# A change to a kernel

A Trainium2 kernel in Tile. Each change is traced through the code before it is run; then its result is given, and at the end why.

## The inputs

From the reference program:

~~~python
kernel_name = 'mk_decoder_preln_d1_seqx_r4_e81e9e'
~~~

The reference program's inputs, by name, type and shape:

~~~text
x: float32 [16, 256, 256]
ctx_1024: float32 [16, 256, 256]
L0_attn_W_qkv: float32 [16, 256, 48]
L0_attn_W_out: float32 [16, 16, 256]
L0_xattn_ifgate_w: float32 [16, 768]
L0_xattn_ifgate_b: float32 [16]
L0_xattn_outnorm_w: float32 [256]
L0_ffn_router_w: float32 [256, 8]
L0_ffn_router_b: float32 [8]
L0_ffn_expert_up: float32 [8, 1024, 256]
L0_ffn_expert_down: float32 [8, 256, 1024]
~~~

## The kernel

This version passes the check below. Parts that the changes do not touch are left out, as marked.

~~~python
import math
from contextlib import ExitStack
import numpy as np
import concourse.bass as bass
import concourse.tile as tile
from concourse import mybir
from concourse.bass_utils import run_bass_kernel_spmd
from concourse.masks import make_identity
from concourse._compat import with_exitstack
F32 = mybir.dt.float32
I32 = mybir.dt.int32
SP, PE, ACT = mybir.EngineType.SP, mybir.EngineType.PE, mybir.EngineType.Activation
AF = mybir.ActivationFunctionType
ALU = mybir.AluOpType
AX = mybir.AxisListType
PSUM = bass.MemoryType.PSUM
P = 128
B, S, D = 16, 256, 256
NA, HA = 16, 16
NQ = NA // 4
NX, HX = 8, 32
E, FF = 8, 1024
SC = S // P
DC = D // P
FC = FF // P
GB = 8
UB = 4
TB = 256
HP = 32
PB = 3
UT = UB * SC
EARLY = 2
SUB = TB // P
REGION = B * S
TOKENS = B * S
ROW = D + E + 1
def halves(u):
    return (2 * u * UB * S - E * (P - 1)) // P + 1
HALF = [halves(1)]
PAIR = [(halves(2) - HALF[0] - E) // 2]
PAIR.append((halves(3) - HALF[0] - 2 * PAIR[0] - E) // 2)
PAIR.append((halves(4) - HALF[0] - 2 * sum(PAIR) - E) // 2)
HALF.append((2 * TOKENS + E * (P - 1)) // P - HALF[0] - 2 * sum(PAIR))
FIRST = HALF[0]
SECOND = FIRST + PAIR[0]
THIRD = SECOND + PAIR[1]
NBLK = THIRD + PAIR[2] + HALF[1]
GAP = 12
UPS = 3
AHEAD = 4
CAP = 15.0
LN_EPS = 1e-5
NORM_EPS = 1e-6
BACKEND_EPS = 5e-5
@with_exitstack
def decoder_layer(
    ctx: ExitStack,
# ... lines 58 to 70 left out
):
    nc = tc.nc
    const = ctx.enter_context(tc.tile_pool(name="const", bufs=1))
    xpool = ctx.enter_context(tc.tile_pool(name="x", bufs=1))
    dram = ctx.enter_context(tc.tile_pool(name="dram", bufs=1, space=bass.MemoryType.DRAM))
    nc.scalar.preload_act_table_set("natural_log_exp_and_others")
    xs = []
    for g in range(B // GB):
        xg = xpool.tile([P, GB, SC, ROW], F32, tag=f"x{g}", name=f"x{g}")
        xs.append(xg)
    def load(b):
        nc.sync.dma_start(out=xs[b // GB][:, b % GB, :, :D], in_=x[b].rearrange("(c p) d -> p c d", p=P))
    def xtile(b, c):
        return xs[b // GB][:, b % GB, c, :D]
    ident = const.tile([P, P], F32, name="ident")
    make_identity(nc, ident)
    ones = const.tile([P, P], F32, name="ones")
    nc.gpsimd.memset(ones, 1.0)
    earlier = const.tile([P, P], F32, name="earlier")
    nc.gpsimd.affine_select(
        out=earlier, in_=ones, compare_op=ALU.is_ge, fill=0.0, base=-1, pattern=[[1, P]], channel_multiplier=-1
    )
    mask_a = const.tile([P, SC, P], F32, name="mask_a")
    nc.gpsimd.memset(mask_a, 0.0)
    nc.gpsimd.affine_select(
        out=mask_a, in_=mask_a, compare_op=ALU.is_ge, fill=1e10, base=0,
        pattern=[[0, SC], [-1, P]], channel_multiplier=1,
    )
    gain = const.tile([P, D], F32, name="gain")
    wrout_sb = const.tile([P, DC, E], F32, name="wrout_sb")
    brout_sb = const.tile([P, E], F32, name="brout_sb")
    def counted(shape, pattern, base, by_partition, name):
        i = const.tile(shape, I32, name=f"{name}_i")
        nc.gpsimd.iota(i, pattern=pattern, base=base, channel_multiplier=by_partition)
        f = const.tile(shape, F32, name=name)
        nc.gpsimd.tensor_copy(f, i)
        return f
    regions = counted([P, E], [[REGION, E]], 0, 0, "regions")
    numbers = counted([P, SUB, E], [[P, SUB], [0, E]], 0, 1, "numbers")
# ... lines 110 to 112 left out
    token = counted([P, B * SC], [[P, B * SC]], 0, 1, "token")
    for g in range(B // GB):
        nc.gpsimd.tensor_copy(
            xs[g][:, :, :, D + E].rearrange("p b c -> p (b c)"), token[:, g * GB * SC : (g + 1) * GB * SC]
        )
    table = dram.tile([E * REGION + TB, ROW], F32, tag="table", name="table")
    acc = dram.tile([TOKENS + TB, D], F32, tag="acc", name="acc")
    free = const.tile([P, E], F32, name="free")
    nc.vector.tensor_copy(free, regions)
    given = const.tile([P, E], F32, name="given")
    nc.vector.memset(given, 0.0)
    def statistics(b, mv, rstd):
        for c in range(SC):
            st = lstm.tile([P, 6], F32, tag="st", name="st", bufs=4)
            nc.vector.bn_stats(st, xtile(b, c))
            nc.vector.bn_aggr(mv[:, c, :], st)
        nc.vector.tensor_scalar(rstd, mv[:, :, 1], LN_EPS, None, ALU.add)
        nc.scalar.activation(rstd, rstd, AF.Ln)
        nc.scalar.activation(rstd, rstd, AF.Exp, scale=-0.5)
    def normalized(xn, b, mv, rstd, engine=nc.gpsimd):
        for c in range(SC):
            engine.tensor_scalar(
                xn[:, c, :], xtile(b, c), mv[:, c, 0:1], rstd[:, c : c + 1], ALU.subtract, ALU.mult
            )
    def transposed(pool, src):
        ps = pool.tile([P, DC, S], F32, tag="t", name="ps_t")
        for dc in range(DC):
            for c in range(SC):
                nc.tensor.transpose(ps[:, dc, c * P : (c + 1) * P], src(c, dc), ident)
        return ps
    mixers = ExitStack()
    lstm = mixers.enter_context(tc.tile_pool(name="lstm", bufs=2))
    ps_t = ctx.enter_context(tc.tile_pool(name="ps_t", bufs=2, space=PSUM))
    attention = ExitStack()
    ps_p = attention.enter_context(tc.tile_pool(name="ps_p", bufs=3, space=PSUM))
    singles = []
    def bank(shape, name):
        if singles:
            return singles[0].tile(shape, F32, tag="s", name=name)
        ps = ps_p.tile([P, 2, 512], F32, tag="s", name=name)[:, 0, : math.prod(shape[1:])]
        if len(shape) == 3:
            return ps.rearrange("p (a b) -> p a b", a=shape[1])
        if len(shape) == 4:
            return ps.rearrange("p (a b c) -> p a b c", a=shape[1], b=shape[2])
        return ps
    def four(name):
        if singles:
            tiles = [singles[0].tile([P, 3 * P], F32, tag="s", name=name) for _ in range(4)]
            return tiles, [(slice(h, h + 1), t[:, None, :]) for h, t in enumerate(tiles)]
        pairs_ = [ps_p.tile([P, 2, 512], F32, tag="s", name=name)[:, :, : 3 * P] for _ in range(2)]
        return [p[:, h, :] for p in pairs_ for h in range(2)], [
            (slice(2 * j, 2 * j + 2), p) for j, p in enumerate(pairs_)
        ]
    att = attention.enter_context(tc.tile_pool(name="att", bufs=2, side="right"))
    big = attention.enter_context(tc.tile_pool(name="big", bufs=1, side="right"))
    extra = const.tile([P, 1], F32, name="extra")
    nc.vector.tensor_reduce(extra, ident.rearrange("p (g h) -> p g h", h=HP)[:, :, HA], AX.X, ALU.add)
    ks = []
    for i in range(2):
        kt = big.tile([P, NQ, S], F32, tag=f"kt{i}", name=f"kt{i}")
        nc.vector.tensor_copy(kt.rearrange("p q s -> p (q s)"), extra.to_broadcast([P, NQ * S]))
        ks.append(kt)
    wqk_in = lstm.tile([P, DC, 2 * NA * HA], F32, tag="mb", name="wqk_in")
    wv_sb = big.tile([P, DC, NA * HA], F32, tag="wv_sb", name="wv_sb")
    wout_sb = lstm.tile([P, 2, D], F32, tag="xn", name="wout_sb", bufs=3)
# ... lines 178 to 187 left out
    wqk_sb = big.tile([P, DC, NA, 2, HA], F32, tag="wqk_sb", name="wqk_sb")
# ... lines 189 to 194 left out
    for i in range(2):
        v = big.tile([P, SC, NA, HP], F32, tag=f"v{i}", name=f"v{i}")
# ... lines 197 to 199 left out
    for i in range(2):
        m = big.tile([P, SC, HP], F32, tag=f"mxs{i}", name=f"mxs{i}")
        nc.gpsimd.memset(m, 0.0)
        mxs.append(m)
    wq = const.tile([P, SC, NA], F32, name="wq")
    def output_sums():
        ps = ps_t.tile([P, D], F32, tag="t", name="ps_wsum")
        for c in range(2):
            nc.tensor.matmul(ps, lhsT=ones, rhs=wout_sb[:, c, :], start=c == 0, stop=c == 1)
        own = const.tile([P, P // NA], F32, name="own")
        nc.vector.tensor_reduce(own, ident.rearrange("p (i l) -> p i l", l=NA), AX.X, ALU.add)
        for c in range(SC):
            wsel = big.tile([P, NA, P // NA], F32, tag="wsel", name="wsel")
# ... lines 213 to 216 left out
            nc.vector.tensor_reduce(wq[:, c, :], wsel, AX.X, ALU.add)
    def step(f, *args):
        return lambda: f(*args)
    seq, quads = {}, {}
    def start1(b):
        mv = lstm.tile([P, SC, 2], F32, tag="mv1", name="mv1")
        rstd = lstm.tile([P, SC], F32, tag="rstd1", name="rstd1")
        statistics(b, mv, rstd)
        xn = lstm.tile([P, SC, D], F32, tag="xn", name="xn", bufs=3)
        normalized(xn, b, mv, rstd, nc.gpsimd if b else nc.vector)
        seq[b] = {"xn": xn}
    def turn1(b):
        xn = seq[b]["xn"]
        ps = transposed(ps_t, lambda c, dc: xn[:, c, dc * P : (dc + 1) * P])
        xnt = att.tile([P, DC, S], F32, tag="xnt", name="xnt", bufs=1)
        nc.scalar.copy(xnt, ps)
        seq[b]["xnt"] = xnt
    def project(b, half):
        xnt = seq[b]["xnt"]
        if half == 0:
            seq[b]["qt"] = att.tile([P, NQ, S], F32, tag="qt", name="qt")
        ps = ps_t.tile([P, 2, S], F32, tag="t", name="ps_qk")
# ... lines 239 to 248 left out
        part = slice(2 * half, 2 * half + 2)
# ... lines 250 to 255 left out
    def project_v(b):
        xnt = seq[b]["xnt"]
        ps = ps_t.tile([P, SC, D], F32, tag="t", name="ps_v")
        for c in range(SC):
            for dc in range(DC):
                nc.tensor.matmul(
                    ps[:, c, :], lhsT=xnt[:, dc, c * P : (c + 1) * P], rhs=wv_sb[:, dc, :],
                    start=dc == 0, stop=dc == DC - 1,
                )
        nc.scalar.copy(vs[b % 2][:, :, :, :HA], ps.rearrange("p c (n h) -> p c n h", n=NA))
    def rows(h):
        return slice(HP * h, HP * h + HP)
    def diagonals(p):
        for block in (p[:, :, :P], p[:, :, S:]):
            nc.gpsimd.affine_select(
                out=block, in_=block, compare_op=ALU.is_ge, fill=0.0, base=0,
                pattern=[[0, 4], [1, P]], channel_multiplier=-1,
            )
    def maxima(k):
        b, quad = divmod(k, NQ)
        qt, kt, mx = seq[b]["qt"], ks[b % 2], mxs[k % 2]
        ps = [ps_p.tile([P, 2, 512], F32, tag="s", name="ps_s") for _ in range(2)]
        def channels(h):
            return slice(HP * h, HP * h + HA)
# ... lines 280 to 289 left out
        less = att.tile([P, 4, SC, P], F32, tag="less", name="less", bufs=1)
        off = att.tile([P, 4], F32, tag="off", name="off")
# ... lines 292 to 300 left out
        rowed = att.tile([P, SC, HP], F32, tag="rowed", name="rowed")
# ... lines 302 to 309 left out
    def weights(k):
        b, quad = divmod(k, NQ)
        kt, qt = ks[b % 2], seq[b]["qt"]
        p = att.tile([P, 4, 3 * P], F32, tag="p", name="p", bufs=PB)
        quads[k]["p"] = p
        ps, parts_ = four("ps_st")
        for h in range(4):
            nc.tensor.matmul(
                ps[h][:, :S], lhsT=kt[rows(h), quad, :P], rhs=qt[rows(h), quad, :], start=True, stop=True
            )
        for h in range(4):
            nc.tensor.matmul(
                ps[h][:, S:], lhsT=kt[rows(h), quad, P:], rhs=qt[rows(h), quad, P:], start=True, stop=True
            )
        for part, x_ in parts_:
            nc.scalar.activation(p[:, part, :], x_, AF.Exp, scale=1.0 / math.sqrt(HA))
        diagonals(p)
    def values(k):
        b, quad = divmod(k, NQ)
        p, v = quads[k]["p"], vs[b % 2]
        if quad == 0:
            seq[b]["avt"] = att.tile([P, NQ, S], F32, tag="avt", name="avt", bufs=1)
        pa = ps_t.tile([P, S], F32, tag="t", name="ps_av")
        for h in range(4):
            nc.tensor.matmul(
                pa[rows(h), :], lhsT=v[:, 0, 4 * quad + h, :], rhs=p[:, h, :S], start=True, stop=False,
                tile_position=(0, HP * h), skip_group_check=True,
            )
        for h in range(4):
            nc.tensor.matmul(
                pa[rows(h), P:], lhsT=v[:, 1, 4 * quad + h, :], rhs=p[:, h, S:], start=False, stop=True,
                tile_position=(0, HP * h), skip_group_check=True,
            )
        nc.scalar.copy(seq[b]["avt"][:, quad, :], pa)
        del quads[k]
    def by_token(b):
        avt = seq[b]["avt"]
        for c in range(SC):
            ps = ps_t.tile([P, NA, HP], F32, tag="t", name="ps_o")
# ... lines 349 to 353 left out
            rs = att.tile([P, NA], F32, tag="rs", name="rs")
            nc.vector.reciprocal(rs, ps[:, :, HA])
            nc.vector.tensor_tensor(rs, rs, wq[:, c, :], ALU.mult)
            nc.vector.tensor_tensor(
                avs[b // GB][:, c, :, b % GB, :].rearrange("p h n -> p n h"),
                ps[:, :, :HA], rs[:, :, None].to_broadcast([P, NA, HA]), ALU.mult,
            )
        del seq[b]
    def reorder(g):
        outs = {}
        def gather(c, h0):
            if h0 == 0:
                outs[c] = lstm.tile([P, P, HA], F32, tag="mb", name="o")
            ps = bank([P, P, 4], "ps_r")
            for h in range(4):
                nc.tensor.transpose(
                    ps[:, :, h], avs[g][:, c, h0 + h, :, :].rearrange("p b n -> p (b n)"), ident
                )
            nc.scalar.copy(outs[c][:, :, h0 : h0 + 4], ps)
        def spread(c, i0, sc):
            ps = bank([P, 4, GB, NA], "ps_x")
            for i in range(4):
                nc.tensor.transpose(
                    ps[:, i].rearrange("p b n -> p (b n)"),
                    outs[c][:, (i0 + i) * NA + sc * 8 :, :][:, :8, :].rearrange("p l h -> p (l h)"),
                    ident,
                )
            at = c * 8 + i0
            dst = xs[g][:, :, sc, :D].rearrange("p b (n i) -> p b n i", i=NA)[:, :, :, at : at + 4]
            nc.vector.tensor_tensor(dst, ps.rearrange("p i b n -> p b n i"), dst, ALU.add)
        gathers = [step(gather, c, h0) for c in range(SC) for h0 in range(0, HA, 4)]
        spreads = [step(spread, c, i0, sc) for c in range(SC) for i0 in (0, 4) for sc in range(SC)]
        return gathers, spreads
    wg = lstm.tile([P, 2 * DC, 2, HP], F32, tag="wg", name="wg", bufs=1)
    nc.gpsimd.memset(wg, 0.0)
    wg_in = lstm.tile([P, 3 * DC, 2 * NX], F32, tag="wg_in", name="wg_in", bufs=1)
    nc.sync.dma_start(out=wg_in, in_=wgate)
# ... lines 391 to 394 left out
    bg = lstm.tile([P, 2], F32, tag="bg", name="bg", bufs=1)
    nc.gpsimd.memset(bg, 0.0)
    for j in range(UB):
        nc.sync.dma_start(out=bg[HP * j : HP * j + NX, :], in_=bgate.rearrange("(i n) -> n i", i=2))
    nc.vector.tensor_scalar(bg, bg, 2.0 / CAP, None, ALU.mult)
    less_cap = lstm.tile([P, 1], F32, tag="less_cap", name="less_cap", bufs=1)
    nc.gpsimd.memset(less_cap, -CAP)
    sumcol = lstm.tile([P, HP], F32, tag="sumcol", name="sumcol", bufs=1)
    nc.gpsimd.memset(sumcol, 0.0)
    nc.gpsimd.memset(sumcol[:, :1], 1.0)
    mix, unit = {}, {}
    def load2(b):
        cin = lstm.tile([P, SC, D], F32, tag="cin", name="cin", bufs=UB + 2)
        nc.sync.dma_start(out=cin, in_=cx[b].rearrange("(c p) d -> p c d", p=P))
        mix.setdefault(b, {})["cin"] = cin
    def quick(b):
        return nc.vector if b >= GB else nc.gpsimd
    def start2(b):
        mv = lstm.tile([P, SC, 2], F32, tag="mv2", name="mv2")
        rstd = lstm.tile([P, SC], F32, tag="rstd2", name="rstd2")
        statistics(b, mv, rstd)
        xn = lstm.tile([P, SC, D], F32, tag="xn", name="xn2", bufs=3)
        normalized(xn, b, mv, rstd, quick(b))
        mix.setdefault(b, {})["xn"] = xn
    def turn2(b):
        m = mix[b]
        m["qt"] = lstm.tile([P, DC, S], F32, tag="qt2", name="qt2", bufs=UB + 1)
        m["ct"] = lstm.tile([P, DC, S], F32, tag="ct2", name="ct2", bufs=UB + 1)
        ps = transposed(ps_t, lambda c, dc: m["cin"][:, c, dc * P : (dc + 1) * P])
        nc.vector.tensor_copy(m["ct"], ps)
        ps = transposed(ps_t, lambda c, dc: m["xn"][:, c, dc * P : (dc + 1) * P])
        nc.scalar.copy(m["qt"], ps)
    def gates(u):
        pg = ps_t.tile([P, 2, S], F32, tag="t", name="ps_g")
        for i in range(2):
            for k in range(2 * DC):
                for j in range(UB):
                    m = mix[u * UB + j]
                    nc.tensor.matmul(
                        pg[rows(j), i, :], lhsT=wg[:, k, i, :], rhs=m["qt" if k < DC else "ct"][:, k % DC, :],
                        start=k == 0, stop=k == 2 * DC - 1, tile_position=(0, HP * j), skip_group_check=True,
                    )
        r = lstm.tile([P, 2, S], F32, tag="r", name="r", bufs=1)
# ... lines 438 to 444 left out
        cs = lstm.tile([P, S], F32, tag="cs", name="cs", bufs=1)
        nc.vector.tensor_tensor_scan(cs, ones[:, :1].to_broadcast([P, S]), nl, 0.0, ALU.mult, ALU.add)
        a = lstm.tile([P, S], F32, tag="a", name="a", bufs=1)
        nc.vector.scalar_tensor_tensor(a, r[:, 0, :], -2.0 * CAP, cs, ALU.mult, ALU.add)
        mm = lstm.tile([P, S], F32, tag="mm", name="mm", bufs=1)
        nc.vector.tensor_tensor_scan(mm, a, a, -3.0e38, ALU.max, ALU.max)
        unit[u] = a, cs, mm
    def gates_out(u):
        a, cs, mm = unit[u]
        scratch = dram.tile([UB, NX, S], F32, tag=f"mm{u}", name=f"mm{u}")
        for j in range(UB):
            nc.sync.dma_start(out=scratch[j], in_=mm[HP * j : HP * j + NX, :])
        nc.vector.tensor_tensor(cs, cs, mm, ALU.subtract)
        unit[u] = a, cs, scratch
    def gates_by_token(u):
        a, cs, scratch = unit[u]
        ps = ps_t.tile([P, 2, SC, P], F32, tag="t", name="ps_g2")
        for i, rowed in enumerate((a, cs)):
            for c in range(SC):
                nc.tensor.transpose(ps[:, i, c, :], rowed[:, c * P : (c + 1) * P], ident)
        at = lstm.tile([P, SC, UB, NX], F32, tag="at", name="at")
        em = lstm.tile([P, SC, UB, NX], F32, tag="em", name="em")
        ps = ps.rearrange("p i c (j h) -> p i c j h", h=HP)[:, :, :, :, :NX]
        nc.vector.tensor_copy(at, ps[:, 0])
        nc.scalar.activation(em, ps[:, 1], AF.Exp, bias=less_cap[:, 0:1])
        nc.vector.tensor_scalar(em, em, BACKEND_EPS, None, ALU.add)
        unit[u] = at, em, scratch
    def maxima2(b):
        mb = lstm.tile([P, NX, S], F32, tag="mb", name="mb")
        nc.sync.dma_start(out=mb, in_=unit[b // UB][2][b % UB].partition_broadcast(P))
        mix[b]["mb"] = mb
        mix[b]["d"], mix[b]["ht"] = {}, {}
    def decay(b, dc):
        at, mb = unit[b // UB][0], mix[b]["mb"]
        d = lstm.tile([P, 4, 3 * P], F32, tag="d", name="d", bufs=PB)
        for h in range(4):
            n = 4 * dc + h
            j = b % UB
            nc.scalar.activation(d[:, h, :S], mb[:, n, :], AF.Exp, bias=at[:, 0, j, n : n + 1], scale=-1.0)
            nc.scalar.activation(d[:, h, S:], mb[:, n, P:], AF.Exp, bias=at[:, 1, j, n : n + 1], scale=-1.0)
        diagonals(d)
        mix[b]["d"][dc] = d
    def scores2(b, dc):
        m, d = mix[b], mix[b]["d"][dc]
        ps, parts_ = four("ps_sc")
        for h in range(4):
            nc.tensor.matmul(
                ps[h][:, :S], lhsT=m["ct"][rows(h), dc, :P], rhs=m["qt"][rows(h), dc, :], start=True, stop=True
            )
        for h in range(4):
            nc.tensor.matmul(
                ps[h][:, S:], lhsT=m["ct"][rows(h), dc, P:], rhs=m["qt"][rows(h), dc, P:],
                start=True, stop=True,
            )
        for part, p in parts_:
            nc.vector.scalar_tensor_tensor(
                d[:, part, :], p, 1.0 / math.sqrt(HX), d[:, part, :], ALU.mult, ALU.mult
            )
    def values2(b, dc):
        m = mix[b]
        cin, d = m["cin"], m["d"].pop(dc)
        m["ht"][dc] = lstm.tile([P, 2, S], F32, tag="ht", name="ht", bufs=3)
        ps = ps_t.tile([P, 2, S], F32, tag="t", name="ps_h")
        for i in range(2):
            for c in range(SC):
                for h in range(4):
                    n = 4 * dc + h
                    nc.tensor.matmul(
                        ps[rows(h), i, c * P :],
                        lhsT=cin[:, c, n * HX : (n + 1) * HX] if i == 0 else sumcol,
                        rhs=d[:, h, :S] if c == 0 else d[:, h, S:],
                        start=c == 0, stop=c == SC - 1, tile_position=(0, HP * h), skip_group_check=True,
                    )
        nc.scalar.copy(m["ht"][dc], ps)
    def finish(b):
        m, ht = mix[b], mix[b]["ht"]
        em = unit[b // UB][1]
        pd = ps_t.tile([P, SC, DC, P], F32, tag="t", name="ps_d")
        ps = ps_t.tile([P, SC, DC, P], F32, tag="t", name="ps_hn")
# ... lines 524 to 529 left out
        den = lstm.tile(shape, F32, tag="den", name="den")
# ... lines 531 to 537 left out
        sq = lstm.tile([P, SC * NX, HX], F32, tag="sq", name="sq", bufs=1)
        nc.scalar.activation(sq, flat, AF.Square)
        g = lstm.tile([P, SC * NX], F32, tag="g", name="g")
# ... lines 541 to 554 left out
    def layer3(b):
        u, j = divmod(b, UB)
        if j == 0:
            routed[u] = {
                "mv": lstm.tile([P, UT, 2], F32, tag="mv3", name="mv3"),
                "rstd": lstm.tile([P, UT], F32, tag="rstd3", name="rstd3"),
                "logit": lstm.tile([P, UT, E], F32, tag="logit", name="logit", bufs=1),
            }
        r, part = routed[u], slice(SC * j, SC * j + SC)
# ... lines 564 to 567 left out
        for other in added:
            tc.declare_no_dep(i.ins, other, reason="blocks given out before have none of these tokens")
    def scale3(b):
        u, j = divmod(b, UB)
        r = routed[u]
        for c in range(SC):
            i = SC * j + c
            quick(b).tensor_scalar(
                xtile(b, c), xtile(b, c), r["mv"][:, i, 0:1], r["rstd"][:, i : i + 1], ALU.subtract, ALU.mult
            )
    def turn3(b):
        ps = transposed(ps_t, lambda c, dc: xtile(b, c)[:, dc * P : (dc + 1) * P])
        xt = lstm.tile([P, DC, S], F32, tag="sq", name="xt3", bufs=1)
        nc.scalar.copy(xt, ps)
        routed[b // UB]["xt"] = xt
    def logits(b):
        u, j = divmod(b, UB)
        xt = routed[u]["xt"]
        if j == 0:
            routed[u]["rowed"] = lstm.tile([P, 2, S], F32, tag="r", name="rowed", bufs=1)
        ps = ps_t.tile([P, S], F32, tag="t", name="ps_l")
        part = slice(HP * j, HP * j + E)
# ... lines 590 to 595 left out
    def logits_by_token(u):
        rowed, logit = routed[u]["rowed"], routed[u]["logit"]
        ps = ps_t.tile([P, SC, P], F32, tag="t", name="ps_lt")
        for c in range(SC):
            nc.tensor.transpose(ps[:, c, :], rowed[:, 0, c * P : (c + 1) * P], ident)
        for c in range(SC):
            nc.vector.tensor_tensor(
                logit.rearrange("p (j c) e -> p c j e", c=SC)[:, c],
                ps[:, c, :].rearrange("p (j r) -> p j r", r=HP)[:, :, :E],
                brout_sb[:, None, :].to_broadcast([P, UB, E]), ALU.add,
            )
    def by_tile(t):
        return t[:, :, None].to_broadcast([P, UT, E])
    def by_expert(t):
        return t[:, None, :].to_broadcast([P, UT, E])
    def small(tag, shape=(P, UT, E), bufs=1):
        return lstm.tile(list(shape), F32, tag=tag, name=tag, bufs=bufs)
    def softmax3(u):
        logit = routed[u]["logit"]
        red = small("red", (P, UT))
        nc.vector.tensor_reduce(red, logit, AX.X, ALU.max)
        nc.vector.tensor_tensor(logit, logit, by_tile(red), ALU.subtract)
        nc.scalar.activation(logit, logit, AF.Exp)
    def choose(u):
# ... lines 620 to 625 left out
        chosen = lstm.tile([P, 2, UT, E], F32, tag="chosen", name="chosen", bufs=1)
# ... lines 627 to 647 left out
    def count(u):
        r = routed[u]
        ps = ps_t.tile([P, UT + 1, E], F32, tag="t", name="ps_n")
        for k in range(UT):
            nc.tensor.matmul(
                ps[:, k:UT, :].rearrange("p t e -> p (t e)"), lhsT=ones if k else earlier,
                rhs=r["sel"][:, : UT - k, :].rearrange("p t e -> p (t e)"), start=k == 0, stop=k == UT - 1,
                skip_group_check=True,
            )
        nc.tensor.matmul(ps[:, UT, :], lhsT=ones, rhs=r["number"], start=True, stop=True, skip_group_check=True)
        slot = small("slot")
        nc.vector.tensor_tensor(slot, ps[:, :UT, :], by_expert(free), ALU.add)
        nc.vector.tensor_tensor(free, free, ps[:, UT, :], ALU.add)
        mine = lstm.tile([P, 2, UT, E], F32, tag="mine", name="mine", bufs=1)
# ... lines 662 to 664 left out
        place = lstm.tile([P, 2, UT], I32, tag="place", name="place")
        nc.vector.tensor_copy(place, placef)
        r["place"] = place
    def send(place, row):
        i = nc.gpsimd.indirect_dma_start(
            out=table, out_offset=bass.IndirectOffsetOnAxis(ap=place, axis=0), in_=row, in_offset=None,
            bounds_check=E * REGION - 1, oob_is_err=False,
        )
        for other in sent:
            tc.declare_no_dep(i.ins, other, reason="the slots of any two rows differ")
        for other in fetched:
            tc.declare_no_dep(i.ins, other, reason="blocks given out before have no slot that was still free")
        sent.append(i.ins)
    def send_unit(u, c0, c1):
        g, t0 = divmod(u * UT, GB * SC)
        source = xs[g].rearrange("p b c r -> p (b c) r")
        for i in range(c0, c1):
            for k in range(2):
                send(routed[u]["place"][:, k, i : i + 1], source[:, t0 + i, :])
    plans, blk = {}, {}
    def plan(pool, ids, size, last=False):
        n, name = len(ids), f"p{ids[0]}"
        k = size // P
        def tile_(tag, shape, own=False):
            return pool.tile(list(shape), F32, tag=f"{tag}{name if own else ''}", name=tag, bufs=1)
        def count_over(have, cnt, nt):
            over = tile_("over", (P, E, TOKENS // P))[:, :, :nt]
            nc.vector.tensor_tensor(
                over, cnt[:, :, None].to_broadcast([P, E, nt]),
                thresholds[:, None, :nt].to_broadcast([P, E, nt]), ALU.is_gt,
            )
            nc.vector.tensor_reduce(have, over, AX.X, ALU.add)
# ... lines 697 to 702 left out
        if k > 1:
            nc.vector.tensor_scalar(cnt, have, 0.5 - k, float(P) / k, ALU.add, ALU.mult)
            count_over(have, cnt, TOKENS // size)
        end, begin = tile_("end", (P, E)), tile_("begin", (P, E))
        nc.vector.tensor_tensor_scan(end, ones[:, :1].to_broadcast([P, E]), have, 0.0, ALU.mult, ALU.add)
        nc.vector.tensor_tensor(begin, end, have, ALU.subtract)
        shape = [P, n, E]
        one, tmp = tile_("one", shape, True), tile_("tmp", shape, True)
        at = blocks[:, :n, None].to_broadcast(shape)
        nc.vector.tensor_tensor(one, at, begin[:, None, :].to_broadcast(shape), ALU.is_ge)
        nc.vector.tensor_tensor(tmp, at, end[:, None, :].to_broadcast(shape), ALU.is_lt)
        nc.vector.tensor_tensor(one, one, tmp, ALU.mult)
        origin = tile_("origin", (P, E))
        nc.vector.scalar_tensor_tensor(origin, begin, -float(k), given, ALU.mult, ALU.add)
        nc.vector.scalar_tensor_tensor(origin, origin, float(P), regions, ALU.mult, ALU.add)
        which = tile_("which", (P, 2, n), True)
        nc.vector.tensor_tensor(tmp, one, falling[:, None, :].to_broadcast(shape), ALU.mult)
        nc.vector.tensor_reduce(which[:, 0, :], tmp, AX.X, ALU.add)
# ... lines 721 to 729 left out
        nc.vector.tensor_scalar(which[:, 0, :], which[:, 0, :], -1.0, float(E), ALU.mult, ALU.add)
        nc.vector.tensor_scalar(which[:, 0, :], which[:, 0, :], float(E - 1), None, ALU.min)
        whichi = pool.tile([P, 2, n], I32, tag=f"whichi{name}", name="whichi", bufs=1)
        nc.vector.tensor_copy(whichi, which)
        if not last:
            nc.vector.tensor_scalar(end, end, float(n), None, ALU.min)
            nc.vector.tensor_scalar(begin, begin, float(n), None, ALU.min)
            nc.vector.tensor_tensor(end, end, begin, ALU.subtract)
            nc.vector.scalar_tensor_tensor(given, end, float(k), given, ALU.mult, ALU.add)
        for i, b in enumerate(ids):
            plans[b] = one[:, i : i + 1, :], whichi[:1, :, i : i + 1], len(sent)
            blk[b] = {"n": k}
    def mixing(group, slow):
        b0, b1 = group * GB, (group + 1) * GB
        ready = b0 + UB
        u = b0 // UB
        def pause(n):
            return [None] * (n if slow else 0)
        first = [step(load2, b) for b in range(b0, ready)] + [step(start2, b0)]
        for b in range(b0, ready):
            if b + 1 < ready:
                first.append(step(start2, b + 1))
            first.append(step(turn2, b))
        first += [step(gates, u), None, None] + pause(4) + [step(gates_out, u), step(gates_by_token, u), None]
        first += [step(maxima2, b0)] + pause(2)
        units = [[(b, dc) for b in range(v * UB, (v + 1) * UB) for dc in range(DC)] for v in (u, u + 1)]
        gap = [(None, None)] * (GAP if slow else 0)
        halves = units[0] + gap + units[1]
        n, n0 = len(halves), len(units[0]) + len(gap)
        second = {
            0: [(load2, ready), (start2, ready)],
            1: [(load2, ready + 1), (turn2, ready), (start2, ready + 1)],
            2: [(turn2, ready + 1), (start2, ready + 2)],
            4: [(load2, ready + 2), (turn2, ready + 2), (start2, ready + 3)],
            5: [(load2, ready + 3)],
            6: [(turn2, ready + 3), (gates, u + 1)],
        }
        if slow:
            second = {
                0: [(load2, ready)],
                1: [(load2, ready + 1)],
                4: [(load2, ready + 2)],
                6: [(load2, ready + 3)],
                8: [(start2, ready)],
                9: [(turn2, ready), (start2, ready + 1)],
                10: [(turn2, ready + 1), (start2, ready + 2)],
                11: [(turn2, ready + 2), (start2, ready + 3)],
                12: [(turn2, ready + 3)],
                17: [(gates, u + 1)],
            }
        second[n0 - 1] = [(gates_out, u + 1), (gates_by_token, u + 1)]
        end = [(4, finish), (2, values2)] if slow else [(2, values2), (3, finish)]
        lags = ((1, scores2), *end, (5, layer3), (7, scale3), (8, turn3), (9, logits))
        rest, outgoing, part = [], [], 0
        for i in range(n + 16):
            if i < n and halves[i][0] is not None:
                b, dc = halves[i]
                rest.append(step(decay, b, dc))
                if dc == DC - 1 and b + 1 < b1 and b + 1 != ready:
                    rest.append(step(maxima2, b + 1))
            for lag, f in lags:
                if not 0 <= i - lag < n or halves[i - lag][0] is None:
                    continue
                b, dc = halves[i - lag]
                if f in (scores2, values2):
                    rest.append(step(f, b, dc))
                elif dc == DC - 1:
                    rest.append(step(f, b))
                    if f is logits and (b + 1) % UB == 0:
                        v = b // UB
                        rest += pause(1) + [step(logits_by_token, v), step(softmax3, v)] + pause(1)
                        rest += [step(choose, v)] + pause(2) + [step(count, v)] + pause(1)
                        outgoing = [step(send_unit, v, c, c + 1) for c in range(UT)]
            for _ in range(min(2, len(outgoing))):
                rest.append(outgoing.pop(0))
                if not outgoing:
                    rest += [step(f, *args) for f, *args in plans_of[v]]
                    part = part or len(rest)
            rest += [step(*x) for x in second.get(i, [])]
            if i == n0 - 1:
                rest.append(step(maxima2, ready))
        return first, rest[:part], rest[part:]
    avs = {}
    def attend_next(k):
        b, quad = divmod(k, NQ)
        if k < B * NQ:
            maxima(k)
        if b + 1 < B:
            if quad == 0:
                turn1(b + 1)
            elif quad < NQ - 1:
                project(b + 1, quad - 1)
        if 0 <= k - 2 < B * NQ:
            weights(k - 2)
        if 0 <= k - 4 < B * NQ:
            done, part = divmod(k - 4, NQ)
            if done % GB == 0 and part == 0:
                avs[done // GB] = big.tile([P, SC, HA, GB, NA], F32, tag="av", name="av")
            values(k - 4)
        if b + 1 < B and quad == NQ - 1:
            project_v(b + 1)
        if 0 <= k - 4 < B * NQ and part == NQ - 1:
            by_token(done)
        if quad == NQ - 2 and b + 2 < B:
            start1(b + 2)
# ... lines 835 to 841 left out
    nc.vector.tensor_scalar(gain, gain, 1.0, None, ALU.add)
    k0 = GB * NQ + 4
    last = B * NQ + 4
    def take(steps):
        f = steps.pop(0)
        if f is not None:
            f()
    def take_evenly(steps, done, total):
        while steps and (all_steps - len(steps)) * total < all_steps * done:
            take(steps)
    for k in range(k0):
        attend_next(k)
    tail = NBLK - THIRD
    pairs = [THIRD + (2 * i + 1) * tail // (2 * PAIR[2]) for i in range(PAIR[2])]
    rests = [i for i in range(THIRD, NBLK) if i not in pairs]
    late = []
    plans_of = [
        [(lambda: plan(lstm, list(range(FIRST)), P),)],
        [(lambda: plan(moe, list(range(FIRST, SECOND)), TB),)],
        [(lambda: plan(moe, list(range(SECOND, THIRD)), TB),), (lambda: make_pads(),)],
        [
            (lambda: send_pads(),), (lambda: plan(moe, pairs, TB),), (lambda: plan(moe, rests, P, True),),
            (lambda: make_room(),),
        ],
    ]
    gathers, spreads = reorder(0)
    first, rest, end = mixing(0, False)
    steps, kept = gathers + spreads + first + rest, end
    all_steps = len(steps)
    for k in range(k0, last):
        attend_next(k)
        take_evenly(steps, k + 1 - k0, last - k0 - EARLY)
    gathers, spreads = reorder(1)
    for f in gathers:
        f()
    attention.close()
    singles.append(ctx.enter_context(tc.tile_pool(name="ps_s", bufs=6, space=PSUM)))
    moe = ctx.enter_context(tc.tile_pool(name="moe", bufs=2, side="right", reuse_waits="tile"))
    unused = []
    def make_pads():
        pad = moe.tile([P, SUB, ROW], F32, tag="pad", name="pad", bufs=1)
        unused.append(pad)
        nc.gpsimd.memset(pad, 0.0)
        nc.vector.tensor_scalar(pad[:, :, D + E], numbers[:, :, 0], float(TOKENS), None, ALU.add)
        i = nc.sync.dma_start(out=acc[TOKENS:].rearrange("(c p) d -> p c d", p=P), in_=pad[:, :, :D])
        for other in added:
            tc.declare_no_dep(i.ins, other, reason="full blocks have no unused slots")
        i = nc.sync.dma_start(out=table[E * REGION :].rearrange("(c p) d -> p c d", p=P), in_=pad)
        for other in sent + fetched:
            tc.declare_no_dep(i.ins, other, reason="these rows are behind all regions")
    def send_pads():
        ends = moe.tile([P, E], F32, tag="ends", name="ends", bufs=1)
        nc.vector.tensor_scalar(ends, regions, float(REGION), None, ALU.add)
        padf = moe.tile([P, E], F32, tag="padf", name="padf", bufs=1)
        nc.vector.tensor_tensor(padf, numbers[:, 0, :], free, ALU.add)
        beyond = moe.tile([P, E], F32, tag="beyond", name="beyond", bufs=1)
        nc.vector.tensor_tensor(beyond, padf, ends, ALU.is_ge)
        nc.vector.scalar_tensor_tensor(padf, beyond, 1e6, padf, ALU.mult, ALU.add)
        padi = moe.tile([P, E], I32, tag="padi", name="padi", bufs=1)
        nc.vector.tensor_copy(padi, padf)
        for e in range(E):
            send(padi[:, e : e + 1], unused[0][:, 0, :])
    def load_rows(i):
        n = blk[i]["n"]
        s = nc.values_load(plans[i][1][:, 1], engines=[SP], min_val=0, max_val=E * REGION)
        r = moe.tile([P, SUB, ROW], F32, tag="rows", name="rows")
        f = nc.sync.dma_start(out=r[:, :n], in_=table[bass.ds(s, n * P)].rearrange("(c p) d -> p c d", p=P))
        for other in sent[plans[i][2] :]:
            tc.declare_no_dep(f.ins, other, reason="the block's slots were taken when it was given out")
        fetched.append(f.ins)
        blk[i]["r"] = r
    def load_up(i):
        e = nc.values_load(plans[i][1][:, 0], engines=[SP], min_val=0, max_val=E - 1)
        pool = late[0] if i >= THIRD else moe
        up = pool.tile([P, DC, FF], F32, tag="up", name="up", bufs=UPS if pool is moe else AHEAD + 1)
        nc.sync.dma_start(out=up, in_=wup[bass.ds(e, 1)].rearrange("o p c f -> p (o c) f"))
        blk[i].update(up=up, e=e)
    def load_down(i):
        pool = late[0] if i >= THIRD else moe
        down = pool.tile([P, FC, D], F32, tag="down", name="down")
        nc.sync.dma_start(out=down, in_=wdown[bass.ds(blk[i]["e"], 1)].rearrange("o p c d -> p (o c) d"))
        blk[i]["down"] = down
    def turn_block(i):
        m = blk[i]
        n, r = m["n"], m["r"]
        ps = ps_t.tile([P, DC, n * P], F32, tag="t", name="ps_r")
        for dc in range(DC):
            for c in range(n):
                nc.tensor.transpose(ps[:, dc, c * P : (c + 1) * P], r[:, c, dc * P : (dc + 1) * P], ident)
        xt = moe.tile([P, DC, TB], F32, tag="xt", name="xt")
        nc.vector.tensor_copy(xt[:, :, : n * P], ps)
        w = moe.tile([P, SUB, E], F32, tag="w", name="w", bufs=1)
        nc.vector.tensor_tensor(w[:, :n], r[:, :n, D : D + E], plans[i][0].to_broadcast([P, n, E]), ALU.mult)
        wt = moe.tile([P, SUB], F32, tag="wt", name="wt", bufs=6)
        nc.vector.tensor_reduce(wt[:, :n], w[:, :n], AX.X, ALU.add)
        to = moe.tile([P, SUB], I32, tag="to", name="to", bufs=6)
        nc.vector.tensor_copy(to[:, :n], r[:, :n, D + E])
        h = moe.tile([P, FC * TB], F32, tag="h", name="h")
        m.update(xt=xt, wt=wt, to=to, h=h[:, : FC * n * P].rearrange("p (f t) -> p f t", f=FC))
    def up_part(i, part, direct):
        m = blk[i]
        t = m["n"] * P
        k = 2 * TB // t
        ps = bank([P, k, t], "ps_u")
        for j in range(k):
            f = part * k + j
            for dc in range(DC):
                nc.tensor.matmul(
                    ps[:, j, :], lhsT=m["up"][:, dc, f * P : (f + 1) * P], rhs=m["xt"][:, dc, :t],
                    start=dc == 0, stop=dc == DC - 1,
                )
        h = m["h"][:, part * k : (part + 1) * k, :]
        if direct:
            nc.scalar.activation(h, ps, AF.Gelu)
        else:
            nc.vector.tensor_copy(h, ps)
    def gelu_block(i):
        h = blk[i]["h"].rearrange("p f t -> p (f t)")
        nc.scalar.activation(h, h, AF.Gelu)
    def down_part(i, c):
# ... lines 962 to 967 left out
        y = moe.tile([P, D], F32, tag="y", name="y", bufs=4)
        nc.vector.tensor_scalar(y, ps, m["wt"][:, c : c + 1], None, ALU.mult)
        a = nc.gpsimd.indirect_dma_start(
            out=acc, out_offset=bass.IndirectOffsetOnAxis(ap=m["to"][:, c : c + 1], axis=0),
            in_=y, in_offset=None, bounds_check=TOKENS + TB - 1, oob_is_err=True, compute_op=ALU.add,
        )
        if c:
            tc.declare_no_dep(a.ins, added[-1], reason="the tokens of an expert's slots differ")
        added.append(a.ins)
    def make_room():
        mixers.close()
        late.append(ctx.enter_context(tc.tile_pool(name="late", bufs=AHEAD + 1, reuse_waits="tile")))
    first, rest, end = mixing(1, True)
    start = spreads + first
    begin = []
    while kept or start:
        begin += start[:1] + kept[:1]
        start, kept = start[1:], kept[1:]
    parts = [(0, FIRST - 6, begin), (FIRST - 6, SECOND - 3, rest), (SECOND - 3, THIRD - 3, end)]
    def size(i0, i1):
        return sum(1 if i < FIRST else 2 for i in range(i0, i1))
    with tc.manual_schedule(engines={PE, ACT, SP}):
        for i in range(2):
            load_rows(i)
            load_up(i)
        load_down(0)
        for _ in range(2 * (len(spreads) + 3)):
            take(parts[0][2])
        turn_block(0)
        ups = downs = THIRD
        for i in range(NBLK + 1):
            direct = i >= THIRD - 2
            work = []
            if i + 2 < NBLK:
                load_rows(i + 2)
            if i + 2 >= THIRD:
                while ups < min(i + AHEAD + 1, NBLK):
                    load_up(ups)
                    ups += 1
                while downs < min(i + AHEAD, NBLK):
                    load_down(downs)
                    downs += 1
            if i - 1 >= 0 and not blk[i - 1].get("direct"):
                gelu_block(i - 1)
                if i < THIRD - 2:
                    nc.scalar.preload_act_table_set("natural_log_exp_and_others")
            if i < NBLK:
                blk[i]["direct"] = direct
                work += [step(up_part, i, part, direct) for part in range(2 * blk[i]["n"])]
            if i + 2 < THIRD:
                work.append(step(load_up, i + 2))
            if i + 1 < NBLK:
                work.append(step(turn_block, i + 1))
            if i >= 1:
                work += [step(down_part, i - 1, c) for c in range(blk[i - 1]["n"])]
            i0, i1, steps = next((x for x in parts if x[0] <= i < x[1]), (0, 1, []))
            if i == i0:
                all_steps = len(steps)
            for j, f in enumerate(work):
                f()
                if j:
                    over = size(i0, i) * len(work) + size(i, i + 1) * (j + 1)
                    take_evenly(steps, over, size(i0, i1) * len(work))
            if i + 1 < THIRD:
                load_down(i + 1)
    nc.sync.dma_start(out=out.rearrange("b s d -> (b s) d"), in_=acc[:TOKENS])
# ... lines 1034 to 1036 left out
):
# ... lines 1038 to 1055 left out
    arrays = {f"in_{k}": np.ascontiguousarray(v) for k, v in arrays.items()}
    nc = bacc.Bacc("TRN2", target_bir_lowering=False, num_devices=1)
    args = [
        nc.dram_tensor(k, v.shape, mybir.dt.from_np(v.dtype), kind="ExternalInput").ap() for k, v in arrays.items()
    ]
    args.append(nc.dram_tensor("out_x", (B, S, D), F32, kind="ExternalOutput").ap())
    with tile.TileContext(nc) as tc:
        decoder_layer(tc, *args)
    r = run_bass_kernel_spmd(nc, [arrays], core_ids=[0])
    return r.results[0]["out_x"]
~~~

## The check

Each version is built for the chip and then run in the instruction-level simulator with its race detector on. The run must end, and the outputs must be finite and agree with the reference within bounds. A version can fail by a data race, a semaphore race, a deadlock, NaN or inf, wrong values, a read of memory that it has not written, or a refusal by the build. The simulator fills memory that was never written with NaN and refuses most reads of bytes that still belong to an earlier tile. Tile gives a tile its slot at its first write; tiles of one tag take their slots in the order in which the code first writes them, while other ready work may be reordered; a deadlock over slots is found when the kernel is built.

## Change 1, to the kernel above

~~~diff
--- before.py
+++ after.py
@@ -45,7 +45,7 @@
 SECOND = FIRST + PAIR[0]
 THIRD = SECOND + PAIR[1]
 NBLK = THIRD + PAIR[2] + HALF[1]
-GAP = 12
+GAPS = 12, 12
 UPS = 3
 AHEAD = 4
 CAP = 15.0
@@ -407,14 +407,14 @@
         cin = lstm.tile([P, SC, D], F32, tag="cin", name="cin", bufs=UB + 2)
         nc.sync.dma_start(out=cin, in_=cx[b].rearrange("(c p) d -> p c d", p=P))
         mix.setdefault(b, {})["cin"] = cin
-    def quick(b):
-        return nc.vector if b >= GB else nc.gpsimd
+    def quick(b, first=UB):
+        return nc.vector if b >= first else nc.gpsimd
     def start2(b):
         mv = lstm.tile([P, SC, 2], F32, tag="mv2", name="mv2")
         rstd = lstm.tile([P, SC], F32, tag="rstd2", name="rstd2")
         statistics(b, mv, rstd)
         xn = lstm.tile([P, SC, D], F32, tag="xn", name="xn2", bufs=3)
-        normalized(xn, b, mv, rstd, quick(b))
+        normalized(xn, b, mv, rstd, quick(b, GB))
         mix.setdefault(b, {})["xn"] = xn
     def turn2(b):
         m = mix[b]
@@ -739,33 +739,33 @@
         for i, b in enumerate(ids):
             plans[b] = one[:, i : i + 1, :], whichi[:1, :, i : i + 1], len(sent)
             blk[b] = {"n": k}
-    def mixing(group, slow):
+    def mixing(group):
         b0, b1 = group * GB, (group + 1) * GB
         ready = b0 + UB
         u = b0 // UB
-        def pause(n):
-            return [None] * (n if slow else 0)
         first = [step(load2, b) for b in range(b0, ready)] + [step(start2, b0)]
         for b in range(b0, ready):
             if b + 1 < ready:
                 first.append(step(start2, b + 1))
             first.append(step(turn2, b))
-        first += [step(gates, u), None, None] + pause(4) + [step(gates_out, u), step(gates_by_token, u), None]
-        first += [step(maxima2, b0)] + pause(2)
+        first += [step(gates, u), None, None] + [None] * (4 * group) + [step(gates_out, u), step(gates_by_token, u), None]
+        first += [step(maxima2, b0)] + [None] * (2 * group)
         units = [[(b, dc) for b in range(v * UB, (v + 1) * UB) for dc in range(DC)] for v in (u, u + 1)]
-        gap = [(None, None)] * (GAP if slow else 0)
+        gap = [(None, None)] * GAPS[group]
         halves = units[0] + gap + units[1]
         n, n0 = len(halves), len(units[0]) + len(gap)
-        second = {
-            0: [(load2, ready), (start2, ready)],
-            1: [(load2, ready + 1), (turn2, ready), (start2, ready + 1)],
-            2: [(turn2, ready + 1), (start2, ready + 2)],
-            4: [(load2, ready + 2), (turn2, ready + 2), (start2, ready + 3)],
-            5: [(load2, ready + 3)],
-            6: [(turn2, ready + 3), (gates, u + 1)],
-        }
-        if slow:
-            second = {
+        second = [
+            {
+                0: [(load2, ready), (start2, ready)],
+                1: [(load2, ready + 1), (turn2, ready), (start2, ready + 1)],
+                2: [(turn2, ready + 1), (start2, ready + 2)],
+                4: [(load2, ready + 2), (turn2, ready + 2), (start2, ready + 3)],
+                5: [(load2, ready + 3)],
+                6: [(turn2, ready + 3), (gates, u + 1)],
+                8: [(gates_out, u + 1)],
+                n0 - 1: [(gates_by_token, u + 1), (maxima2, ready)],
+            },
+            {
                 0: [(load2, ready)],
                 1: [(load2, ready + 1)],
                 4: [(load2, ready + 2)],
@@ -776,10 +776,10 @@
                 11: [(turn2, ready + 2), (start2, ready + 3)],
                 12: [(turn2, ready + 3)],
                 17: [(gates, u + 1)],
-            }
-        second[n0 - 1] = [(gates_out, u + 1), (gates_by_token, u + 1)]
-        end = [(4, finish), (2, values2)] if slow else [(2, values2), (3, finish)]
-        lags = ((1, scores2), *end, (5, layer3), (7, scale3), (8, turn3), (9, logits))
+                n0 - 1: [(gates_out, u + 1), (gates_by_token, u + 1), (maxima2, ready)],
+            },
+        ][group]
+        lags = ((1, scores2), (4, finish), (2, values2), (5, layer3), (7, scale3), (8, turn3), (9, logits))
         rest, outgoing, part = [], [], 0
         for i in range(n + 16):
             if i < n and halves[i][0] is not None:
@@ -797,18 +797,19 @@
                     rest.append(step(f, b))
                     if f is logits and (b + 1) % UB == 0:
                         v = b // UB
-                        rest += pause(1) + [step(logits_by_token, v), step(softmax3, v)] + pause(1)
-                        rest += [step(choose, v)] + pause(2) + [step(count, v)] + pause(1)
+                        pause = [None] * min(v, 1)
+                        rest += pause + [step(logits_by_token, v), step(softmax3, v)] + pause
+                        rest += [step(choose, v)] + 2 * pause + [step(count, v)] + pause
                         outgoing = [step(send_unit, v, c, c + 1) for c in range(UT)]
+            if i == n:
+                scored = len(rest)
             for _ in range(min(2, len(outgoing))):
                 rest.append(outgoing.pop(0))
                 if not outgoing:
                     rest += [step(f, *args) for f, *args in plans_of[v]]
                     part = part or len(rest)
             rest += [step(*x) for x in second.get(i, [])]
-            if i == n0 - 1:
-                rest.append(step(maxima2, ready))
-        return first, rest[:part], rest[part:]
+        return first, rest[:part], rest[part:scored], rest[max(part, scored) :]
     avs = {}
     def attend_next(k):
         b, quad = divmod(k, NQ)
@@ -865,8 +866,8 @@
         ],
     ]
     gathers, spreads = reorder(0)
-    first, rest, end = mixing(0, False)
-    steps, kept = gathers + spreads + first + rest, end
+    first, rest, *kept = mixing(0)
+    steps = gathers + spreads + first + rest
     all_steps = len(steps)
     for k in range(k0, last):
         attend_next(k)
@@ -977,13 +978,13 @@
     def make_room():
         mixers.close()
         late.append(ctx.enter_context(tc.tile_pool(name="late", bufs=AHEAD + 1, reuse_waits="tile")))
-    first, rest, end = mixing(1, True)
-    start = spreads + first
-    begin = []
-    while kept or start:
-        begin += start[:1] + kept[:1]
-        start, kept = start[1:], kept[1:]
-    parts = [(0, FIRST - 6, begin), (FIRST - 6, SECOND - 3, rest), (SECOND - 3, THIRD - 3, end)]
+    def together(x, y):
+        at = sorted([((i + 1) / (len(x) + 1), f) for i, f in enumerate(x)] + [((i + 1) / (len(y) + 1), f) for i, f in enumerate(y)], key=lambda t: t[0])
+        return [f for _, f in at]
+    first, rest, *end = mixing(1)
+    n = first.index(None) - 1
+    begin = spreads + kept[0] + together(first[:n], kept[1]) + first[n:]
+    parts = [(0, FIRST - 3, begin), (FIRST - 3, SECOND - 3, rest), (SECOND - 3, THIRD - 3, end[0] + end[1])]
     def size(i0, i1):
         return sum(1 if i < FIRST else 2 for i in range(i0, i1))
     with tc.manual_schedule(engines={PE, ACT, SP}):
@@ -991,7 +992,7 @@
             load_rows(i)
             load_up(i)
         load_down(0)
-        for _ in range(2 * (len(spreads) + 3)):
+        for _ in range(len(spreads) + len(kept[0])):
             take(parts[0][2])
         turn_block(0)
         ups = downs = THIRD
~~~

### Trace

1. The diff by hunk.
   - `GAP = 12` becomes `GAPS = 12, 12`, so group 0 also gets 12 empty trips.
   - `quick(b, first=UB)`: `scale3` runs on VectorE from b=4 instead of b=8. `start2` passes `GB`, so it keeps its engines. Buffer that `scale3` rewrites: `xs`.
   - `mixing(group)`: `first` is the same. For group 0, `second` moves `gates_out` to trip 8, and `gates_by_token` and `maxima2(ready)` to trip 19. Tags: `a`, `cs`, `mm`, `at`, `em`, `mb`.
   - `lags`: both groups run `finish` at lag 4, ahead of `values2` at lag 2. Tags: `ht`, `sq`, PSUM tag `t`.
   - Pauses now depend on `v`, and `scored` cuts the list a second time.
   - Step lists: `steps`, `begin`, `together`, the `parts` bounds (0,6), (6,10), (10,18), and the opening count of takes.

2. Sizes. `halves(1)` = (2048-1016)//128+1 = 9, so FIRST=9. `halves(2)`=25 gives PAIR[0]=(25-9-8)//2=4 and SECOND=13. `halves(3)`=41 gives 8 and THIRD=21. `halves(4)`=57 gives PAIR[2]=8, HALF[1]=71-9-40=22 and NBLK=51. In `mixing`, n=28 and n0=20. Indices 0..7 are the first unit, 8..19 are empty, and 20..27 are the second unit.

3. `quick`. Is `scale3` legal on VectorE? It is an SBUF-to-SBUF `tensor_scalar` with two fp32 [P,1] scalars, in place, on the same bytes as before. The later readers (`turn3` on PE, `send` on GpSimd) are ordered by tracked dependencies on `xs`. It was already used this way for b>=8. Closed.

4. `ht`, bufs=3. For local sequence b, `values2` runs at 2b+2 and 2b+3, and `finish(b)` at 2b+5. The next sequence's `values2` runs at 2b+4 and at 2b+5, the latter after `finish`, because `finish` now precedes it in `lags`. At 2b+5 the live tiles are ht(b,0), ht(b,1), ht(b+1,0). That is three, and the fourth comes after the release. It fits exactly, and only because of that order.

5. `d`, bufs=3. `decay` at trip i takes the slot of d(i-3), whose `values2` ran at i-1. For `sq`, bufs=1, `finish` falls on odd trips (index+4) and `turn3` on odd trips after it in the list. `logits` reads `xt` on the following even trip, before the next `finish`. No tile of the tag is written while an earlier one still has a later reader. Part of `finish` is left out and is not guessed at.

6. `cin` bufs=6, `qt2`/`ct2` bufs=5 in group 0. `load2(6)` at trip 4 takes cin(0), last read by `values2(0,1)` at trip 3. `load2(7)` at trip 5 takes cin(1), last read at trip 5 in the lags part, before `second`. `turn2(5)` at trip 2 takes qt(0), last read by `scores2(0,1)` at trip 2. `turn2(7)` at trip 6 takes qt(2), read at trip 6 before it. Closed.

7. Unit tiles. `gates(1)` at trip 6 leaves `(a, cs, mm)`. `gates_out` at trip 8 turns this into `(a, cs, scratch)`. `gates_by_token` and then `maxima2(4)` come at trip 19. `maxima2` reads `unit[1][2]`, which is the scratch, already written. `decay(4)` at trip 20 finds `at` and `mb`. The `r` tag: `gates(1)` at 6 comes before `rowed` of `logits(0)` at trip 10. `a`, `cs` and `mm` (bufs=1) have no new claimant until `gates(2)`. Every name has its writer first.

8. The cuts. `logits(3)` is at trip 7+9=16, sends go out two per trip at 16..19, and `plans_of[0]` lands at 19, so `part` stops just before `gates_by_token(1)`. `scored` is set at trip 28 after its lags, so it includes `scores2(7,1)`. Hence `kept[0]` holds all unit 1 decay and scores, and `kept[1]` starts at trip 29 with `finish(6)`, `values2(7,1)` and so on, through `logits(7)` at 36 and `plans_of[1]` at 39. `scored` is always assigned, as n=28 < 44. For group 1, `end[0] + end[1]` restores the whole tail.

9. Attention phase: is `av` (bufs=1) overwritten before `gathers` read it? Steps: 8+8+19 plus `rest`. `rest` is 8 decay, 3 maxima2, 8 scores2, 8 values2, 5×4 per-sequence steps, 4 routing, 8 sends, 1 plan and 14 from `second`, in all 74. The total is 109. `by_token(8)` comes at k=39. By k=38 the condition is taken·30 >= 327, so 11 steps are taken, more than the 8 gathers. At k=65 done equals 30, so all are taken before `attention.close()`. Closed.

10. `mb`, bufs=2, shared with `reorder`. `gathers` of group 1 create outs[0] and outs[1], holding both slots. `begin` starts with `spreads`, the last readers, and `maxima2(4)` follows in `kept[0]`. Were `kept` placed first, SP would wait for PE work behind it. Here `rest` contains no pending `mb`: `decay(3)` is done at trip 7. On SP only `load_rows`, `load_up` and `load_down` precede, and these use fresh `moe` slots. `maxima2(b+1)` waits for `decay(b-1)`, which is earlier in ACT order. No cycle.

11. `together`. `first.index(None)-1` = 12, the place of `gates(2)`. `first[:12]` is loads, starts and turns, so `gates(2)` follows all of `kept[1]` and its `r` tile follows `rowed` of unit 1. The sort by key is stable and keeps each list's order. `load2(8)` takes cin(2) and `load2(11)` cin(5), while `values2(7,1)` needs cin(7). `turn2(8..11)` take qt(3..6), all past `scores2`. `start2(8)` needs group 1 attention plus `spreads`, both earlier. at(2) replaces at(0), and em(1) survives for `finish(7)`.

12. Plans before use. The opening takes 8 + len(kept[0]) steps. Part 0 empties by i=5, because at the last j `over` equals the total. `load_rows(9)` comes at i=7, so `plans[9]` exists. Part 1 empties at i=9, and `load_rows(13)` is at i=11. Part 2 empties at i=17, and `load_rows(21)` and `late[0]` are used at i=19. No KeyError or empty list.

13. Dropped dependencies. `load_rows` ignores `sent[plans[i][2]:]`, and each plan still follows its own unit's last send. `layer3` ignores `added`: blocks 0..8 carry only unit 0 tokens, and `down_part(9, 0)` is emitted at i=10, after `layer3(4..7)` have gone by i=5. For unit 2, `rest` ends at i=9 and block 13 is added at i=14. `make_pads` and `send_pads` keep their places among the plans. The stated reasons hold. The Trainium skill's DMA page warns that an accumulating DMA loses writes to the same bytes; the rows here differ.

14. PSUM and space. No tag, shape or bufs changes. All `kept` steps run with `singles` set, six tiles plus two of `ps_t`, eight banks. `scores2` of unit 0 runs while `ps_p` is open.

15. Weighing. No fault was found. The riskiest new accesses are the third `ht` slot, closed by `(4, finish), (2, values2)`, and `mb` against `reorder(1)`, closed by `begin = spreads + kept[0] + ...`. What remains is hidden tags in `finish` and `choose`. The forecast is that it passes.

Verdict before the run: it passes the check (chance of passing: 88 in 100).

### Result

The version passed the check.

## Why change 1 passed

A near version deadlocked:

~~~text
DeadlockException: Deadlock detected!
Tile o_5701 (needed by I-5707, InstTensorCopy from kernel.py::372) is waiting for a slot of tag 'mb' of pool 'lstm' (bufs=2); all of that tag's slots are held by mb_5534, o_5676.
Tile ps_r_5720 (needed by I-5721, InstMatmult from kernel.py::369) is waiting for a slot of tag 's' of pool 'ps_p' (bufs=3); all of that tag's slots are held by ps_r_5702, ps_r_5708, ps_r_5714.
If the tiles on a line above must be live at the same time, raise bufs= for their tag or give some of them another tag.
  line 1063, in kernel: with tile.TileContext(nc) as tc:
~~~

From that version to this one:

~~~diff
--- before.py
+++ after.py
@@ -46,5 +46,5 @@
 THIRD = SECOND + PAIR[1]
 NBLK = THIRD + PAIR[2] + HALF[1]
-GAPS = 8, 12
+GAPS = 12, 12
 UPS = 3
 AHEAD = 4
@@ -984,5 +984,5 @@
     first, rest, *end = mixing(1)
     n = first.index(None) - 1
-    begin = together(spreads, kept[0]) + together(first[:n], kept[1]) + first[n:]
+    begin = spreads + kept[0] + together(first[:n], kept[1]) + first[n:]
     parts = [(0, FIRST - 3, begin), (FIRST - 3, SECOND - 3, rest), (SECOND - 3, THIRD - 3, end[0] + end[1])]
     def size(i0, i1):
~~~

The tightest place is tag `mb` (bufs=2) of pool `lstm`, which `maxima2` and the `o` tiles of `reorder` share. `for f in gathers: f()` of group 1 runs before `begin` and needs both slots, so no `mb` may still await a `decay` there that is itself held up behind these `gathers`.

`GAPS = 12, 12` ensures this. Then n0=20, and the fourth pair of sends comes at trip 19. `part` is set there, before `second[19]` appends `maxima2(4)`. The attention phase therefore ends with `decay(3)`, of trips 6 and 7, as the last user of `mb`.

With `GAPS = 8, 12`, n0=16 and `maxima2(4)` falls at trip 15. The cut stays at trip 19, so `rest` also holds `decay(4)`, `decay(5)`, `maxima2(5)` and, at trip 19, `maxima2(6)`. `decay(6)` comes at trips 20 and 21, in `kept`. The message's `mb_5534` is then the tile of `maxima2(6)`, still awaiting `decay(6)`, `o_5676` is `outs[0]`, and `o_5701` is `outs[1]`, which finds no slot. `ps_r_5720` then waits behind it in `ps_p`.

The rule over slots comes from the message; the order comes from the code. `begin = spreads + kept[0] + ...` further frees both `o` tiles before `maxima2(4)`; 12 trips with the old interleaving is not run.

On a chip. No chip run of this version is shown, and a pass in the simulator leaves that open.

The trace in hindsight. The forecast was right. Step 10 decided it: "`rest` contains no pending `mb`", resting on step 8's cut before `gates_by_token(1)`. That is the condition the near version broke.

Recounted: 9, 4, 8, 8, 22 and 51 blocks; 74 and 109 steps; 11 taken by k=38; `by_token(8)` at k=39; three `ht` tiles live.

Step 15 credits `mb` to `begin = spreads + kept[0] + ...` alone. The near run stops at the `gathers`, ahead of `begin`, so the 12 empty trips are the first guard. The pass settles the doubts over `ht`, `sq` and the plans for the checker. Steps 5 and 6 partly rested on left-out lines of `finish`.

To carry over. When a step list is cut and its parts are issued in different phases, find for each tile written before the cut the part that holds its last reader, and count the slots its tag still holds when a later phase claims them.
